# A change to a kernel

A Trainium2 kernel in Tile. Each change is traced through the code before it is run; then its result is given, and at the end why.

## The reference

~~~python
import numpy as np
import jax
import jax.numpy as jnp
def _softmax(x, axis=-1):
    return jax.nn.softmax(x, axis=axis)
def _gelu(x):
    return jax.nn.gelu(x, approximate=True)
def _silu(x):
    return jax.nn.silu(x)
def _sigmoid(x):
    return jax.nn.sigmoid(x)
def _layernorm(x, axis=-1, eps=1e-5):
    m = jnp.mean(x, axis=axis, keepdims=True)
    v = jnp.var(x, axis=axis, keepdims=True)
    return (x - m) / jnp.sqrt(v + eps)
def _scatter_add(tgt, idx, src, axis=0):
    return tgt.at[idx].add(src)
def _segment_sum(src, seg, n):
    return jax.ops.segment_sum(src, seg, n)
kernel_name = 'mk_adj_preln_d2_adj_256_2c36fb'
def setup_inputs(seed: int = 0):
    np.random.seed(seed)
    _w = jnp.asarray
    def _rec_inputs():
        import jax
        import jax.numpy as jnp
        _gk = jax.random.key(seed)
        x = -0.0005207 + 1.001 * jax.random.normal(jax.random.fold_in(_gk, 1), (16, 1024, 256), jnp.float32)
        _a = jax.random.bernoulli(jax.random.fold_in(_gk, 2), 0.015625, (16, 1024, 1024))
        _a = jnp.logical_or(_a, jnp.swapaxes(_a, -1, -2))
        _a = jnp.logical_or(_a, jnp.eye(1024, dtype=bool))
        adj = _a.astype(jnp.int32)
        return x, adj
    x, adj = _rec_inputs()
    def _L0_gnn_setup():
        import jax, jax.numpy as jnp
        import numpy as np
        B, N, D, H = (4, 2048, 256, 8)
        HD = D // H
        DFF = 4 * D
        EPS = 1e-05
        def layer_norm(x, gamma, beta):
            mu = jnp.mean(x, axis=-1, keepdims=True)
            var = jnp.mean(jnp.square(x - mu), axis=-1, keepdims=True)
            return (x - mu) * jax.lax.rsqrt(var + EPS) * gamma + beta
        key = jax.random.key(seed)
        ks = jax.random.split(key, 10)
        x = jax.random.normal(ks[0], (B, N, D), dtype=jnp.float32)
        adj = jax.random.randint(ks[1], (B, N, N), 0, 2).astype(jnp.int32)
        idx = jnp.arange(N)
        adj = adj.at[:, idx, idx].set(1)
        gamma1 = 1.0 + 0.02 * jax.random.normal(ks[2], (D,), dtype=jnp.float32)
        beta1 = 0.02 * jax.random.normal(ks[3], (D,), dtype=jnp.float32)
        gamma2 = 1.0 + 0.02 * jax.random.normal(ks[4], (D,), dtype=jnp.float32)
        beta2 = 0.02 * jax.random.normal(ks[5], (D,), dtype=jnp.float32)
        W1 = 0.02 * jax.random.normal(ks[6], (D, DFF), dtype=jnp.float32)
        b1 = 0.01 * jax.random.normal(ks[7], (DFF,), dtype=jnp.float32)
        W2 = 0.02 * jax.random.normal(ks[8], (DFF, D), dtype=jnp.float32)
        b2 = 0.01 * jax.random.normal(ks[9], (D,), dtype=jnp.float32)
        return {'x': x, 'adj_matrix': adj, 'gamma1': gamma1, 'beta1': beta1, 'gamma2': gamma2, 'beta2': beta2, 'W1': W1, 'b1': b1, 'W2': W2, 'b2': b2}
    _L0_gnn_all = _L0_gnn_setup()
    _L0_gnn_in = {k: v for k, v in _L0_gnn_all.items() if k in ('gamma1', 'beta1', 'gamma2', 'beta2', 'W1', 'b1', 'W2', 'b2', )}
    del _L0_gnn_all
    def _L1_gnn_setup():
        import jax, jax.numpy as jnp
        import numpy as np
        B, N, F_IN, F_OUT = (1, 8192, 256, 256)
        ALPHA = 0.2
        NEG_INF = -9000000000000000.0
        key = jax.random.key(seed)
        ks = jax.random.split(key, 8)
        feat = jax.random.normal(ks[0], (B, N, F_IN), dtype=jnp.float32)
        adj = jax.random.randint(ks[1], (B, N, N), 0, 2, dtype=jnp.int32)
        s = 1.414 * (6.0 / (F_IN + F_OUT)) ** 0.5
        W = jax.random.uniform(ks[2], (F_IN, F_OUT), minval=-s, maxval=s, dtype=jnp.float32)
        a_1 = jax.random.normal(ks[3], (F_OUT, 1), dtype=jnp.float32) * 0.1
        a_2 = jax.random.normal(ks[4], (F_OUT, 1), dtype=jnp.float32) * 0.1
        a_12 = jax.random.normal(ks[5], (F_OUT, F_OUT), dtype=jnp.float32) * (1.0 / F_OUT ** 0.5)
        W_1 = jax.random.uniform(ks[6], (F_IN, F_OUT), minval=-s, maxval=s, dtype=jnp.float32)
        W_2 = jax.random.uniform(ks[7], (F_IN, F_OUT), minval=-s, maxval=s, dtype=jnp.float32)
        return {'feat': feat, 'adj': adj, 'W': W, 'a_1': a_1, 'a_2': a_2, 'a_12': a_12, 'W_1': W_1, 'W_2': W_2}
    _L1_gnn_all = _L1_gnn_setup()
    _L1_gnn_in = {k: v for k, v in _L1_gnn_all.items() if k in ('W', 'a_1', 'a_2', 'a_12', 'W_1', 'W_2', )}
    del _L1_gnn_all
    return {
        "x": x,
        "adj": adj,
        "L0_gnn_gamma1": _L0_gnn_in["gamma1"],
        "L0_gnn_beta1": _L0_gnn_in["beta1"],
        "L0_gnn_gamma2": _L0_gnn_in["gamma2"],
        "L0_gnn_beta2": _L0_gnn_in["beta2"],
        "L0_gnn_W1": _L0_gnn_in["W1"],
        "L0_gnn_b1": _L0_gnn_in["b1"],
        "L0_gnn_W2": _L0_gnn_in["W2"],
        "L0_gnn_b2": _L0_gnn_in["b2"],
        "L1_gnn_W": _L1_gnn_in["W"],
        "L1_gnn_a_1": _L1_gnn_in["a_1"],
        "L1_gnn_a_2": _L1_gnn_in["a_2"],
        "L1_gnn_a_12": _L1_gnn_in["a_12"],
        "L1_gnn_W_1": _L1_gnn_in["W_1"],
        "L1_gnn_W_2": _L1_gnn_in["W_2"],
    }
def reference(x, adj, L0_gnn_gamma1, L0_gnn_beta1, L0_gnn_gamma2, L0_gnn_beta2, L0_gnn_W1, L0_gnn_b1, L0_gnn_W2, L0_gnn_b2, L1_gnn_W, L1_gnn_a_1, L1_gnn_a_2, L1_gnn_a_12, L1_gnn_W_1, L1_gnn_W_2):
    import jax
    import jax.numpy as jnp
    def _L0_gnn_ref(x, adj_matrix, gamma1, beta1, gamma2, beta2, W1, b1, W2, b2):
        import jax, jax.numpy as jnp
        import numpy as np
        B, N, D, H = (4, 2048, 256, 8)
        HD = D // H
        DFF = 4 * D
        EPS = 1e-05
        def layer_norm(x, gamma, beta):
            mu = jnp.mean(x, axis=-1, keepdims=True)
            var = jnp.mean(jnp.square(x - mu), axis=-1, keepdims=True)
            return (x - mu) * jax.lax.rsqrt(var + EPS) * gamma + beta
        b_, n_, d_ = x.shape
        normed = layer_norm(x, gamma1, beta1)
        qkv = normed.reshape(b_, n_, H, HD).transpose(0, 2, 1, 3)
        scale = 1.0 / jnp.sqrt(jnp.asarray(HD, dtype=x.dtype))
        scores = jnp.einsum('bhqd,bhkd->bhqk', qkv, qkv) * scale
        mask = adj_matrix[:, None, :, :] > 0
        masked = jnp.where(mask, scores, -jnp.inf)
        attn = jax.nn.softmax(masked, axis=-1)
        out = jnp.einsum('bhqk,bhkd->bhqd', attn, qkv)
        out = out.transpose(0, 2, 1, 3).reshape(b_, n_, d_)
        x = x + out
        y = layer_norm(x, gamma2, beta2)
        mlp = jax.nn.gelu(y @ W1 + b1, approximate=False) @ W2 + b2
        return x + mlp
    def _L1_gnn_ref(feat, adj, W, a_1, a_2, a_12, W_1, W_2):
        import jax, jax.numpy as jnp
        import numpy as np
        B, N, F_IN, F_OUT = (1, 8192, 256, 256)
        ALPHA = 0.2
        NEG_INF = -9000000000000000.0
        h = jnp.matmul(feat, W)
        Ax = jnp.matmul(h, a_1)
        Ay = jnp.matmul(h, a_2)
        A_xy = jnp.matmul(jnp.matmul(h, a_12), jnp.swapaxes(h, 1, 2))
        logits = jnp.swapaxes(Ax, 1, 2) + Ay + A_xy
        e = jax.nn.leaky_relu(logits, negative_slope=ALPHA)
        e = jnp.where(adj > 0, e, NEG_INF)
        attention = jax.nn.softmax(e, axis=-1)
        h_prime = jnp.matmul(attention, feat)
        h_out = jnp.matmul(feat, W_1) + jnp.matmul(h_prime, W_2)
        return jax.nn.elu(h_out)
    h = jnp.maximum(_layernorm(x, axis=-1), 0.0)
    x = x + _L0_gnn_ref(h, adj, L0_gnn_gamma1, L0_gnn_beta1, L0_gnn_gamma2, L0_gnn_beta2, L0_gnn_W1, L0_gnn_b1, L0_gnn_W2, L0_gnn_b2)
    h = jnp.maximum(_layernorm(x, axis=-1), 0.0)
    x = x + _L1_gnn_ref(h, adj, L1_gnn_W, L1_gnn_a_1, L1_gnn_a_2, L1_gnn_a_12, L1_gnn_W_1, L1_gnn_W_2)
    return x
~~~

## The kernel

This version passes the check below. Parts that the changes do not touch are left out, as marked.

~~~python
import math
from contextlib import ExitStack
import concourse.bass as bass
import concourse.tile as tile
from concourse import mybir
from concourse.masks import make_identity
from concourse._compat import with_exitstack
F32 = mybir.dt.float32
BF16 = mybir.dt.bfloat16
I32 = mybir.dt.int32
AF = mybir.ActivationFunctionType
ALU = mybir.AluOpType
P = 128
EPS = 1e-5
NEG = -(2.0**53)
ALPHA = 0.2
@with_exitstack
def general_path(
    ctx: ExitStack,
    tc: tile.TileContext,
    x: bass.AP,
    adj: bass.AP,
# ... lines 23 to 37 left out
):
    nc = tc.nc
    B, N, D = x.shape
    DFF = W1.shape[1]
    H, HD = 8, D // 8
    SLOT = 64
    NT = N // P
    NPAIR = H // 2
    DC = D // P
    FC = DFF // P
    QW = 512
    NQH = N // QW
    TPH = QW // P
    SCALE = 1.0 / math.sqrt(HD)
    const = ctx.enter_context(tc.tile_pool(name="const", bufs=1))
    xp = ctx.enter_context(tc.tile_pool(name="xp", bufs=2))
    adjp = ctx.enter_context(tc.tile_pool(name="adjp", bufs=2))
    mqp = ctx.enter_context(tc.tile_pool(name="mqp", bufs=NT + 2))
    mkp = ctx.enter_context(tc.tile_pool(name="mkp", bufs=NT))
    bigp = ctx.enter_context(tc.tile_pool(name="bigp", bufs=3))
    midp = ctx.enter_context(tc.tile_pool(name="midp", bufs=5))
    rowp = ctx.enter_context(tc.tile_pool(name="rowp", bufs=5))
    tmpp = ctx.enter_context(tc.tile_pool(name="tmpp", bufs=2))
    smallp = ctx.enter_context(tc.tile_pool(name="smallp", bufs=3))
    psc = ctx.enter_context(tc.tile_pool(name="psc", bufs=3, space=bass.MemoryType.PSUM))
    psm = ctx.enter_context(tc.tile_pool(name="psm", bufs=2, space=bass.MemoryType.PSUM))
    def sc_tile(name):
        return psc.tile([P, 2, QW], F32, tag="sc", name=name)
    def ps_tile(shape, name, dtype=F32):
        return psm.tile(shape, dtype, tag="ps", name=name)
    def load_x():
        xt = xp.tile([P, NT, D], F32, tag="x", name=f"x_{b}")
        nc.sync.dma_start(xt, x[bass.ds(bi, 1)].rearrange("o (t p) d -> p (o t) d", p=P))
        return xt
    def load_mask(t):
        a = adjp.tile([P, N], I32, tag="adj", name=f"adj_{b}_{t}")
        nc.sync.dma_start(a, adj[bass.ds(bi, 1), t * P : (t + 1) * P, :].rearrange("o p k -> p (o k)"))
        m = mqp.tile([P, N], BF16, tag="mq", name=f"mq_{b}_{t}")
        nc.vector.tensor_scalar(m, a, 0.0, NEG, op0=ALU.is_le, op1=ALU.mult)
        return m
    ident = const.tile([P, P], F32, name="ident")
    make_identity(nc, ident)
    identb = const.tile([P, P], BF16, name="identb")
    nc.vector.tensor_copy(identb, ident)
    mhalf = const.tile([P, NT], F32, name="mhalf")
    nc.gpsimd.memset(mhalf, -0.5)
    def broadcast_row(src, name):
        t = const.tile([P, D], F32, name=name)
        nc.scalar.dma_start(t, bass.AP(tensor=src.tensor, offset=src.offset, ap=[[0, P], [1, D]]))
        return t
    def columns(src, n, name):
        t = const.tile([P, n], F32, name=name)
        nc.scalar.dma_start(t, bass.AP(tensor=src.tensor, offset=src.offset, ap=[[1, P], [P, n]]))
        return t
    def weight(src, name):
        k, n = src.shape
        t = const.tile([P, k // P, n], F32, name=name)
        nc.scalar.dma_start(t, src.rearrange("(c p) n -> p c n", p=P))
        return t
# ... lines 97 to 110 left out
    def norm_stats(src, nt, name):
        st = smallp.tile([P, nt, nc.vector.BN_STATS_DIM], F32, tag="st", name=f"st_{name}")
        mv = smallp.tile([P, nt, nc.vector.BN_AGGR_DIM], F32, tag="mv", name=f"mv_{name}")
        for t in range(nt):
            nc.vector.bn_stats(st[:, t, :], src[:, t, :])
            nc.vector.bn_aggr(mv[:, t, :], st[:, t, :])
        ve = smallp.tile([P, nt], F32, tag="ve", name=f"ve_{name}")
        nc.vector.tensor_scalar_add(ve, mv[:, :, 1], EPS)
        rs = smallp.tile([P, nt], F32, tag="rs", name=f"rs_{name}")
        nc.gpsimd.tensor_tensor(rs, ve, mhalf[:, :nt], op=ALU.pow)
        return mv, rs
    def normalize(dst, src, mv, rs, t):
        nc.vector.tensor_scalar(
            dst, src, mv[:, t, 0:1], rs[:, t : t + 1], op0=ALU.subtract, op1=ALU.mult
        )
    b = 0
    with tc.For_i(0, B, 1) as bi:
        xt = load_x()
        mq = [load_mask(t) for t in range(NT)]
        mv, rs = norm_stats(xt, NT, f"a{b}")
        h = midp.tile([P, NT, D], F32, tag="mid", name=f"h_{b}")
# ... lines 132 to 134 left out
        va = bigp.tile([P, NT, H, SLOT], F32, tag="big", name=f"va_{b}")
        nc.gpsimd.memset(va[:, :, :, HD:], 0.0)
        nc.gpsimd.memset(va[:, :, :, HD : HD + 1], 1.0)
        mv, rs = norm_stats(h, NT, f"b{b}")
        kT = bigp.tile([P, NPAIR, N], F32, tag="big", name=f"kT_{b}")
        for t in range(NT):
            nrm = tmpp.tile([P, D], F32, tag="w1", bufs=4, name=f"nrm_{b}_{t}")
# ... lines 142 to 154 left out
        qT = bigp.tile([P, NPAIR, N], F32, tag="big", name=f"qT_{b}")
        for t in range(NT):
            mx = smallp.tile([P, H], F32, tag="mx", name=f"mx_{b}_{t}")
# ... lines 158 to 181 left out
            bad = smallp.tile([P, H], F32, tag="bad", name=f"bad_{b}_{t}")
            nc.vector.tensor_scalar(bad, mx, 1.0e23, 0.0, op0=ALU.mult, op1=ALU.mult)
            qa = tmpp.tile([P, H, SLOT], F32, tag="w2", name=f"qa_{b}_{t}")
# ... lines 185 to 192 left out
        mk = []
        for kt in range(NT):
# ... lines 195 to 197 left out
            m = mkp.tile([P, N], BF16, tag="mk", name=f"mk_{b}_{kt}")
            nc.scalar.copy(m, pt.rearrange("p t q -> p (t q)"))
            mk.append(m)
        def scores(pr, qh, kt):
            sc = sc_tile(f"s2_{b}_{pr}_{qh}_{kt}")
            qs = slice(qh * QW, (qh + 1) * QW)
            for j in range(2):
                nc.tensor.matmul(sc[:, j, :], identb, mk[kt][:, qs], start=True, stop=False)
            for j in range(2):
                r = j * SLOT
                nc.tensor.matmul(
                    sc[:, j, :],
                    kT[r : r + HD + 1, pr, kt * P : (kt + 1) * P],
                    qT[r : r + HD + 1, pr, qs],
                    start=False,
                    stop=True,
                )
            e = rowp.tile([P, 2, QW], F32, tag="row", name=f"e_{b}_{pr}_{qh}_{kt}")
            nc.scalar.activation(e, sc, AF.Exp, scale=SCALE)
            return e
        o_ps = {}
        def weigh(pr, qh, kt, e):
            if kt == 0:
                o_ps[pr, qh] = ps_tile([P, QW], f"o_{b}_{pr}_{qh}")
            o = o_ps[pr, qh]
            for j in range(2):
                nc.tensor.matmul(
                    o[j * SLOT : (j + 1) * SLOT, :],
                    va[:, kt, 2 * pr + j, :],
                    e[:, j, :],
                    start=(kt == 0),
                    stop=(kt == NT - 1),
                )
            if kt < NT - 1:
                return
            os = tmpp.tile([P, QW], F32, tag="w2", name=f"os_{b}_{pr}_{qh}")
            nc.vector.tensor_copy(os, o)
            pt = ps_tile([P, TPH, 2, SLOT], f"pto_{b}_{pr}_{qh}")
            for t in range(TPH):
                nc.tensor.transpose(
                    pt[:, t].rearrange("p j s -> p (j s)"), os[:, t * P : (t + 1) * P], ident
                )
            rl = smallp.tile([P, TPH, 2], F32, tag="rl", name=f"rl_{b}_{pr}_{qh}")
            nc.vector.reciprocal(rl, pt[:, :, :, HD])
            ot = tmpp.tile([P, TPH, 2, HD], F32, tag="w1", bufs=4, name=f"ot_{b}_{pr}_{qh}")
            nc.vector.tensor_mul(
                ot, pt[:, :, :, :HD], rl.unsqueeze(3).to_broadcast([P, TPH, 2, HD])
            )
            hs = h[:, qh * TPH : (qh + 1) * TPH, pr * 2 * HD : (pr + 1) * 2 * HD]
            nc.gpsimd.tensor_add(hs, hs, ot.rearrange("p t j d -> p t (j d)"))
        units = [(pr, qh, kt) for pr in range(NPAIR) for qh in range(NQH) for kt in range(NT)]
        before = None
# ... lines 250 to 255 left out
        mv, rs = norm_stats(h, NT, f"c{b}")
        for qh in range(NQH):
            y = rowp.tile([P, TPH, D], F32, tag="row", name=f"y_{b}_{qh}")
            yT = midp.tile([P, DC, QW], F32, tag="mid", name=f"yT_{b}_{qh}")
# ... lines 260 to 276 left out
            hid = bigp.tile([P, FC, QW], F32, tag="big", name=f"hid_{b}_{qh}")
# ... lines 278 to 303 left out
        mv, rs = norm_stats(xt, NT, f"d{b}")
        fT = midp.tile([P, DC, N], F32, tag="mid", name=f"fT_{b}")
        for qh in range(NQH):
            ft = rowp.tile([P, TPH, D], F32, tag="row", name=f"ft_{b}_{qh}")
# ... lines 308 to 316 left out
        hT = midp.tile([P, DC, N], F32, tag="mid", name=f"hT_{b}")
        tT = midp.tile([P, DC, N], F32, tag="mid", name=f"tT_{b}")
        def project(dst, wt, src, name, bias=None):
            for oc in range(DC):
                pp = sc_tile(f"{name}_{b}_{oc}")
# ... lines 322 to 347 left out
        ay = smallp.tile([P, NT], F32, tag="ay", name=f"ay_{b}")
        nc.vector.tensor_copy(ay, pay)
        gw = midp.tile([P, NT, D], F32, tag="mid", name=f"gw_{b}")
        for t0 in range(0, NT, 2):
# ... lines 352 to 362 left out
        def logits(t):
            lp = sc_tile(f"lg_{b}_{t}")
            for dc in range(DC):
                for c in range(NQH):
                    nc.tensor.matmul(
                        lp[:, c, :],
                        tT[:, dc, t * P : (t + 1) * P],
                        hT[:, dc, c * QW : (c + 1) * QW],
                        start=(dc == 0),
                        stop=(dc == DC - 1),
                    )
            e = rowp.tile([P, N], F32, tag="row", name=f"e1_{b}_{t}")
            nc.scalar.activation(
                e, lp.rearrange("p c k -> p (c k)"), AF.Identity, bias=ay[:, t : t + 1]
            )
            m1 = smallp.tile([P, 3], F32, tag="m1", name=f"m1_{b}_{t}")
            nc.vector.tensor_tensor_reduce(
                e, e, mq[t], 1.0, -3.0e38, op0=ALU.add, op1=ALU.max, accum_out=m1[:, 0:1]
            )
            nc.vector.scalar_tensor_tensor(e, e, ALPHA, e, op0=ALU.mult, op1=ALU.max)
            nc.vector.scalar_tensor_tensor(
                m1[:, 1:2], m1[:, 0:1], ALPHA, m1[:, 0:1], op0=ALU.mult, op1=ALU.max
            )
            nc.vector.tensor_scalar_mul(m1[:, 2:3], m1[:, 1:2], -1.0)
            l1 = smallp.tile([P, 2], F32, tag="l1", name=f"l1_{b}_{t}")
            nc.scalar.activation(e, e, AF.Exp, bias=m1[:, 2:3], accum_out=l1[:, 0:1])
            nc.vector.reciprocal(l1[:, 1:2], l1[:, 0:1])
            return e, l1
        def attend(t, e, l1):
            pt = sc_tile(f"ptp_{b}_{t}").rearrange("p c (k q) -> p (c k) q", q=P)
            for kt in range(NT):
                nc.tensor.transpose(pt[:, kt, :], e[:, kt * P : (kt + 1) * P], ident)
            pT = rowp.tile([P, NT, P], F32, tag="row", name=f"pT_{b}_{t}")
            nc.scalar.copy(pT[:, : NT // 2], pt[:, : NT // 2])
            nc.vector.tensor_copy(pT[:, NT // 2 :], pt[:, NT // 2 :])
            pf = ps_tile([P, D], f"pf_{b}_{t}")
            for dc in range(DC):
                nc.tensor.matmul(
                    pf,
                    fT[:, dc, t * P : (t + 1) * P],
                    wo1[:, dc, :],
                    start=(dc == 0),
                    stop=(dc == DC - 1),
                )
            z = tmpp.tile([P, D], F32, tag="w1", bufs=4, name=f"z_{b}_{t}")
            nc.scalar.copy(z, pf)
            pa = ps_tile([P, D], f"pa_{b}_{t}")
            for kt in range(NT):
                nc.tensor.matmul(
                    pa, pT[:, kt, :], gw[:, kt, :], start=(kt == 0), stop=(kt == NT - 1)
                )
            nc.vector.scalar_tensor_tensor(z, pa, l1[:, 1:2], z, op0=ALU.mult, op1=ALU.add)
            en = tmpp.tile([P, D], F32, tag="w1", bufs=4, name=f"en_{b}_{t}")
            nc.vector.tensor_scalar_min(en, z, 0.0)
            nc.scalar.activation(en, en, AF.Exp)
            nc.vector.tensor_scalar_add(en, en, -1.0)
            nc.vector.scalar_tensor_tensor(z, z, 0.0, en, op0=ALU.max, op1=ALU.add)
            nc.gpsimd.tensor_add(z, z, xt[:, t, :])
            nc.sync.dma_start(out[bass.ds(bi, 1), t * P : (t + 1) * P, :].rearrange("o p d -> p (o d)"), z)
        before = None
        for t in range(NT):
            e, l1 = logits(t)
            if before is not None:
                attend(*before)
            before = (t, e, l1)
        attend(*before)
@with_exitstack
def fast_path(
    ctx: ExitStack,
    tc: tile.TileContext,
    x: bass.AP,
    adj: bass.AP,
    gamma1: bass.AP,
    beta1: bass.AP,
# ... lines 437 to 449 left out
):
    nc = tc.nc
    B, N, D = x.shape
    DFF = W1.shape[1]
    H, HD = 8, D // 8
    GH = 4
    NG = H // GH
    NT = N // P
    DC = D // P
    FC = DFF // P
    QW = 512
    NQH = N // QW
    TPH = QW // P
    CW = 256
    NCH = N // CW
    TPC = CW // P
    SCALE = 1.0 / math.sqrt(HD)
    pool = lambda name, bufs, **kw: ctx.enter_context(tc.tile_pool(name=name, bufs=bufs, **kw))
    const = pool("const", 1)
    xap = pool("xap", 2)
    xbp = pool("xbp", NT + 2)
    adjp = pool("adjp", 2)
    mqp = pool("mqp", 2 * NT)
    mkp = pool("mkp", 2 * NT)
    hp = pool("hp", 2)
    vp = pool("vp", 1)
    midp = pool("midp", 3)
    ep = pool("ep", 4)
    lp1 = pool("lp1", 2)
    tmpp = pool("tmpp", 2)
    smallp = pool("smallp", 3)
    psc = pool("psc", 2, space=bass.MemoryType.PSUM)
    pso = pool("pso", 1, space=bass.MemoryType.PSUM)
    psm = pool("psm", 2, space=bass.MemoryType.PSUM)
    def ps_tile(shape, name, dtype=F32):
        return psm.tile(shape, dtype, tag="ps", name=name)
    def load_mask(b, t):
        m = mqp.tile([P, N], BF16, tag="mq", name=f"mq_{b}_{t}")
        for c in range(0, N, QW):
            a = adjp.tile([P, QW], I32, tag="adj", name=f"adj_{b}_{t}_{c}")
            nc.sync.dma_start(a, adj[b, t * P : (t + 1) * P, c : c + QW])
            nc.vector.tensor_scalar(m[:, c : c + QW], a, 0.0, NEG, op0=ALU.is_le, op1=ALU.mult)
        return m
    masks = {}
    def load_masks(b):
        masks[b] = []
        for t in range(NT):
            masks[b].append(load_mask(b, t))
            yield 0.0
    ident = const.tile([P, P], F32, name="ident")
    make_identity(nc, ident)
    identb = const.tile([P, P], BF16, name="identb")
    nc.vector.tensor_copy(identb, ident)
    ones = const.tile([P, HD], F32, name="ones")
    nc.gpsimd.memset(ones, 1.0)
    mhalf = const.tile([P, NT], F32, name="mhalf")
    nc.gpsimd.memset(mhalf, -0.5)
    def broadcast_row(src, name):
        t = const.tile([P, D], F32, name=name)
        nc.scalar.dma_start(t, bass.AP(tensor=src.tensor, offset=src.offset, ap=[[0, P], [1, D]]))
        return t
    def columns(src, n, name):
        t = const.tile([P, n], F32, name=name)
        nc.scalar.dma_start(t, bass.AP(tensor=src.tensor, offset=src.offset, ap=[[1, P], [P, n]]))
        return t
    def weight(src, name, pad=0):
        k, n = src.shape
        t = const.tile([P, k // P, n + pad], F32, name=name)
        nc.scalar.dma_start(t[:, :, :n], src.rearrange("(c p) n -> p c n", p=P))
        return t
# ... lines 520 to 531 left out
    wm = const.tile([P, DC, D], F32, name="wm")
    w_a1 = const.tile([P, DC], F32, name="w_a1")
    def staged(src, name):
        t = ep.tile([P, DC, D], F32, tag="e", name=name)
        nc.scalar.dma_start(t, src.rearrange("(c p) n -> p c n", p=P))
        return t
    def transposed(src, name):
        dst = ep.tile([P, DC, D], F32, tag="e", name=name)
        for oc in range(DC):
            pt = ps_tile([P, DC, P], f"p_{name}_{oc}")
            for ic in range(DC):
                nc.tensor.transpose(pt[:, ic, :], src[:, ic, oc * P : (oc + 1) * P], ident)
            nc.vector.tensor_copy(dst[:, oc, :], pt.rearrange("p c q -> p (c q)"))
        return dst
    def product(dst, lhs, rhs, n, name):
        for oc in range(DC):
            pp = ps_tile([P, n], f"p_{name}_{oc}")
            for kc in range(DC):
                nc.tensor.matmul(
                    pp,
                    lhs[:, kc, oc * P : (oc + 1) * P],
                    rhs[:, kc, :n],
                    start=(kc == 0),
                    stop=(kc == DC - 1),
                )
            nc.vector.tensor_copy(dst[:, oc, :], pp)
    wT = transposed(staged(W, "wl"), "wT")
    waT = transposed(staged(a_12, "wa"), "waT")
    wb = ep.tile([P, DC, D], F32, tag="e", name="wb")
    product(wb, waT, wT, D, "wb")
    product(wm, wT, wb, D, "wm")
    product(w_a1.unsqueeze(2), wT, a1c.unsqueeze(2), 1, "w_a1")
    product(wo2[:, :, D : D + 1], wT, a2c.unsqueeze(2), 1, "w_a2")
    nc.gpsimd.memset(wo2[:, :, D + 1 : D + 2], 0.0)
    def norm_stats(srcs, name):
        nt = len(srcs)
        st = smallp.tile([P, nt, nc.vector.BN_STATS_DIM], F32, tag="st", name=f"st_{name}")
        mv = smallp.tile([P, nt, nc.vector.BN_AGGR_DIM], F32, tag="mv", name=f"mv_{name}")
        for t in range(nt):
            nc.vector.bn_stats(st[:, t, :], srcs[t])
            nc.vector.bn_aggr(mv[:, t, :], st[:, t, :])
        ve = smallp.tile([P, nt], F32, tag="ve", name=f"ve_{name}")
        nc.vector.tensor_scalar_add(ve, mv[:, :, 1], EPS)
        rs = smallp.tile([P, nt], F32, tag="rs", name=f"rs_{name}")
        nc.gpsimd.tensor_tensor(rs, ve, mhalf[:, :nt], op=ALU.pow)
        return mv, rs
    def normalize(dst, src, mv, rs, t):
        nc.vector.tensor_scalar(
            dst, src, mv[:, t, 0:1], rs[:, t : t + 1], op0=ALU.subtract, op1=ALU.mult
        )
    hs = {}
    def prologue(b, st):
        h = hs[b] = hp.tile([P, NT, D], F32, tag="h", name=f"h_{b}")
        for t0 in range(0, NT, TPC):
            ts = range(t0, t0 + TPC)
            xa = xap.tile([P, TPC, D], F32, tag="xa", name=f"xa_{b}_{t0}")
            nc.sync.dma_start(
                xa, x[b, t0 * P : (t0 + TPC) * P, :].rearrange("(t p) d -> p t d", p=P)
            )
            mv, rs = norm_stats([xa[:, i, :] for i in range(TPC)], f"a{b}_{t0}")
            for i, t in enumerate(ts):
                normalize(h[:, t, :], xa[:, i, :], mv, rs, i)
                nc.scalar.activation(h[:, t, :], h[:, t, :], AF.Relu)
            yield 0.0
        va = st["va"] = vp.tile([P, NT, D], F32, tag="va", name=f"va_{b}")
        kT = st["kT"] = vp.tile([P, NG, N], F32, tag="kT", name=f"kT_{b}")
        for t0 in range(0, NT, TPC):
            mv, rs = norm_stats([h[:, t0 + i, :] for i in range(TPC)], f"b{b}_{t0}")
            for i in range(TPC):
                t = t0 + i
                nrm = tmpp.tile([P, D], F32, tag="w1", bufs=4, name=f"nrm_{b}_{t}")
                normalize(nrm, h[:, t, :], mv, rs, i)
                nc.gpsimd.tensor_mul(nrm, nrm, g1)
                nc.gpsimd.tensor_add(va[:, t, :], nrm, be1)
                pt = ps_tile([P, NG, P], f"ptk_{b}_{t}")
                for g in range(NG):
                    nc.tensor.transpose(pt[:, g, :], va[:, t, g * P : (g + 1) * P], ident)
                nc.scalar.copy(kT[:, :, t * P : (t + 1) * P], pt)
            yield 0.5
        yield from turn_masks(b, 0, st)
    def turn_masks(b, qh, st):
        for k0 in range(0, NT, 2):
            pt = ps_tile([P, 2, QW], f"ptm_{b}_{qh}_{k0}", BF16)
            for i in range(2):
                for t in range(TPH):
                    nc.tensor.transpose(
                        pt[:, i, t * P : (t + 1) * P],
                        masks[b][qh * TPH + t][:, (k0 + i) * P : (k0 + i + 1) * P],
                        identb,
                    )
            m = mkp.tile([P, 2, QW], BF16, tag="mk", bufs=NT, name=f"mk_{b}_{qh}_{k0}")
            nc.scalar.copy(m, pt)
            for i in range(2):
                st[qh, k0 + i] = m[:, i, :]
            yield 0.5
    def attention(b, st):
        va, kT, h = st["va"], st["kT"], hs[b]
        def scores(qh, g, kt):
            qs = slice(qh * QW, (qh + 1) * QW)
            sc = [
                psc.tile([P, 2, QW], F32, tag="sc", name=f"s_{b}_{g}_{qh}_{kt}_{i}")
                for i in range(2)
            ]
            for j in range(GH):
                r = slice(j * HD, (j + 1) * HD)
                nc.tensor.matmul(
                    sc[j // 2][:, j % 2, :],
                    kT[r, g, kt * P : (kt + 1) * P],
                    kT[r, g, qs],
                    start=True,
                    stop=True,
                )
            mb = st[qh, kt].unsqueeze(1).to_broadcast([P, 2, QW])
            es = []
            for i in range(2):
                e = ep.tile([P, 2, QW], F32, tag="e", name=f"e_{b}_{g}_{qh}_{kt}_{i}")
                nc.vector.tensor_tensor(e, sc[i], mb, op=ALU.add)
                nc.scalar.activation(e, e, AF.Exp, scale=SCALE)
                es.append(e)
            return es
        acc = {}
        def weigh(qh, g, kt, es):
            if kt == 0:
                acc[g, qh] = [
                    pso.tile([P, QW], F32, tag=n, name=f"{n}_{b}_{g}_{qh}") for n in ("o", "den")
                ]
            o, den = acc[g, qh]
            for dst, lhs in (
                (o, [va[:, kt, (g * GH + j) * HD : (g * GH + j + 1) * HD] for j in range(GH)]),
                (den, [ones] * GH),
            ):
                for j in range(GH):
                    nc.tensor.matmul(
                        dst[j * HD : (j + 1) * HD, :],
                        lhs[j],
                        es[j // 2][:, j % 2, :],
                        start=(kt == 0),
                        stop=(kt == NT - 1),
                    )
            if kt < NT - 1:
                return
            pts = []
            for src, n in ((den, "ds"), (o, "os")):
                c = tmpp.tile([P, QW], F32, tag="w2", bufs=3, name=f"{n}_{b}_{g}_{qh}")
                (nc.vector.tensor_copy if n == "os" else nc.scalar.copy)(c, src)
                pt = ps_tile([P, TPH, P], f"pt{n}_{b}_{g}_{qh}")
                for t in range(TPH):
                    nc.tensor.transpose(pt[:, t, :], c[:, t * P : (t + 1) * P], ident)
                pts.append(pt.rearrange("p t (j d) -> p t j d", d=HD))
            rl = smallp.tile([P, TPH, GH], F32, tag="rl", name=f"rl_{b}_{g}_{qh}")
            nc.vector.reciprocal(rl, pts[0][:, :, :, 0])
            ot = tmpp.tile([P, TPH, GH, HD], F32, tag="w2", bufs=3, name=f"ot_{b}_{g}_{qh}")
            nc.vector.tensor_mul(ot, pts[1], rl.unsqueeze(3).to_broadcast([P, TPH, GH, HD]))
            ho = h[:, qh * TPH : (qh + 1) * TPH, g * P : (g + 1) * P]
            nc.gpsimd.tensor_add(ho, ho, ot.rearrange("p t j d -> p t (j d)"))
        units = [(qh, g, kt) for qh in range(NQH) for g in range(NG) for kt in range(NT)]
        later = turn_masks(b, 1, st)
        before = None
        for i, u in enumerate(units):
            es = scores(*u)
            if before is not None:
                weigh(*before)
            before = (*u, es)
            if i % 2 == 1 and i >= 5:
                next(later, None)
            yield 3.0
        weigh(*before)
        yield 3.0
    def rest(b):
        h, mq = hs.pop(b), masks.pop(b)
        xt = []
        for t in range(NT):
            xt.append(xbp.tile([P, D], F32, tag="xb", name=f"xb_{b}_{t}"))
            nc.sync.dma_start(xt[t], x[b, t * P : (t + 1) * P, :])
        mv, rs = norm_stats([h[:, t, :] for t in range(NT)], f"c{b}")
        yield 1.0
        def expand(c):
            ts = range(c * TPC, (c + 1) * TPC)
            y = tmpp.tile([P, TPC, D], F32, tag="y", name=f"y_{b}_{c}")
            yT = tmpp.tile([P, DC, CW], F32, tag="yT", name=f"yT_{b}_{c}")
            for i, t in enumerate(ts):
                normalize(y[:, i, :], h[:, t, :], mv, rs, t)
                nc.gpsimd.tensor_add(h[:, t, :], h[:, t, :], b2r)
                nc.gpsimd.tensor_add(xt[t], xt[t], h[:, t, :])
            pt = ps_tile([P, DC, CW], f"pty_{b}_{c}")
            for dc in range(DC):
                for i in range(TPC):
                    nc.tensor.transpose(
                        pt[:, dc, i * P : (i + 1) * P], y[:, i, dc * P : (dc + 1) * P], ident
                    )
            for dc in range(DC):
                nc.vector.tensor_scalar(
                    yT[:, dc, :],
                    pt[:, dc, :],
                    g2[:, dc : dc + 1],
                    be2[:, dc : dc + 1],
                    op0=ALU.mult,
                    op1=ALU.add,
                )
            yield 0.5
            hid = midp.tile([P, FC, CW], F32, tag="mid", name=f"hid_{b}_{c}")
            for f0 in range(0, FC, 2):
                ph = ps_tile([P, 2, CW], f"ph_{b}_{c}_{f0}")
                for i in range(2):
                    for dc in range(DC):
                        nc.tensor.matmul(
                            ph[:, i, :],
                            w1[:, dc, (f0 + i) * P : (f0 + i + 1) * P],
                            yT[:, dc, :],
                            start=(dc == 0),
                            stop=(dc == DC - 1),
                        )
                nc.vector.tensor_tensor(
                    hid[:, f0 : f0 + 2, :],
                    ph,
                    b1c[:, f0 : f0 + 2].unsqueeze(2).to_broadcast([P, 2, CW]),
                    op=ALU.add,
                )
                yield 1.7
            nc.scalar.activation(hid, hid, AF.Gelu)
            return hid
        def contract(c, hid):
            for i in range(TPC):
                t = c * TPC + i
                po = ps_tile([P, D], f"po_{b}_{t}")
                for f in range(FC):
                    nc.tensor.matmul(
                        po,
                        hid[:, f, i * P : (i + 1) * P],
                        w2[:, f, :],
                        start=(f == 0),
                        stop=(f == FC - 1),
                    )
                    if f == FC // 2 - 1:
                        yield 1.7
                nc.vector.tensor_add(xt[t], po, xt[t])
                yield 1.7
        before = None
        for c in range(NCH):
            hid = yield from expand(c)
            if before is not None:
                yield from contract(*before)
            before = (c, hid)
        yield from contract(*before)
        mv, rs = norm_stats(xt, f"d{b}")
        fT = midp.tile([P, DC, N], F32, tag="mid", name=f"fT_{b}")
        for c in range(NCH):
            ft = tmpp.tile([P, TPC, D], F32, tag="y", name=f"ft_{b}_{c}")
            pt = ps_tile([P, DC, CW], f"ptf_{b}_{c}")
            for i in range(TPC):
                t = c * TPC + i
                normalize(ft[:, i, :], xt[t], mv, rs, t)
                for dc in range(DC):
                    nc.tensor.transpose(
                        pt[:, dc, i * P : (i + 1) * P], ft[:, i, dc * P : (dc + 1) * P], ident
                    )
            nc.scalar.activation(fT[:, :, c * CW : (c + 1) * CW], pt, AF.Relu)
            yield 0.5
        tT = midp.tile([P, DC, N], F32, tag="mid", name=f"tT_{b}")
        for qh in range(NQH):
            for oc in range(DC):
                pp = ps_tile([P, QW], f"ptT_{b}_{oc}_{qh}")
                for dc in range(DC):
                    nc.tensor.matmul(
# ... lines 796 to 806 left out
                )
                yield 1.7
        gw = midp.tile([P, NT, D + 2], F32, tag="gw", bufs=1, name=f"gw_{b}")
        for t in range(NT):
            pg = ps_tile([P, D + 2], f"pg_{b}_{t}")
            for dc in range(DC):
                nc.tensor.matmul(
# ... lines 814 to 818 left out
                )
            nc.scalar.copy(gw[:, t, :], pg)
            yield 0.9
        def logits(t):
            e = lp1.tile([P, N], F32, tag="e1", name=f"e1_{b}_{t}")
            for c in range(NQH):
                lg = ps_tile([P, QW], f"lg_{b}_{t}_{c}")
                for dc in range(DC):
                    nc.tensor.matmul(
                        lg,
                        tT[:, dc, t * P : (t + 1) * P],
                        fT[:, dc, c * QW : (c + 1) * QW],
                        start=(dc == 0),
                        stop=(dc == DC - 1),
                    )
                nc.scalar.activation(
                    e[:, c * QW : (c + 1) * QW], lg, AF.Identity, bias=gw[:, t, D : D + 1]
                )
                yield 1.7
            m1 = smallp.tile([P, 3], F32, tag="m1", name=f"m1_{b}_{t}")
            nc.vector.tensor_tensor_reduce(
                e, e, mq[t], 1.0, -3.0e38, op0=ALU.add, op1=ALU.max, accum_out=m1[:, 0:1]
            )
            nc.vector.scalar_tensor_tensor(e, e, ALPHA, e, op0=ALU.mult, op1=ALU.max)
            nc.vector.scalar_tensor_tensor(
                m1[:, 1:2], m1[:, 0:1], ALPHA, m1[:, 0:1], op0=ALU.mult, op1=ALU.max
            )
            nc.vector.tensor_scalar_mul(m1[:, 2:3], m1[:, 1:2], -1.0)
            l1 = smallp.tile([P, 2], F32, tag="l1", name=f"l1_{b}_{t}")
            nc.scalar.activation(e, e, AF.Exp, bias=m1[:, 2:3], accum_out=l1[:, 0:1])
            nc.vector.reciprocal(l1[:, 1:2], l1[:, 0:1])
            return e, l1
        def attend(t, e, l1):
            z = tmpp.tile([P, D], F32, tag="w1", bufs=4, name=f"z_{b}_{t}")
            pf = ps_tile([P, D], f"pf_{b}_{t}")
            for dc in range(DC):
                nc.tensor.matmul(
                    pf,
                    fT[:, dc, t * P : (t + 1) * P],
                    wo1[:, dc, :],
                    start=(dc == 0),
                    stop=(dc == DC - 1),
                )
            nc.scalar.copy(z, pf)
            pTs = []
            for k0 in range(0, NT, TPH):
                pt = ps_tile([P, TPH, P], f"ptp_{b}_{t}_{k0}")
                for i in range(TPH):
                    nc.tensor.transpose(pt[:, i, :], e[:, (k0 + i) * P : (k0 + i + 1) * P], ident)
                pT = lp1.tile([P, TPH, P], F32, tag="pT", bufs=3, name=f"pT_{b}_{t}_{k0}")
                nc.scalar.copy(pT, pt)
                pTs.append(pT)
            yield 1.7
            pa = ps_tile([P, D], f"pa_{b}_{t}")
            for kt in range(NT):
                nc.tensor.matmul(
                    pa,
                    pTs[kt // TPH][:, kt % TPH, :],
                    gw[:, kt, :D],
                    start=(kt == 0),
                    stop=(kt == NT - 1),
                )
                if kt == TPH - 1:
                    yield 1.7
            nc.vector.scalar_tensor_tensor(z, pa, l1[:, 1:2], z, op0=ALU.mult, op1=ALU.add)
            en = tmpp.tile([P, D], F32, tag="w1", bufs=4, name=f"en_{b}_{t}")
            nc.vector.tensor_scalar_min(en, z, 0.0)
            nc.scalar.activation(en, en, AF.Exp)
            nc.vector.tensor_scalar_add(en, en, -1.0)
            nc.vector.scalar_tensor_tensor(z, z, 0.0, en, op0=ALU.max, op1=ALU.add)
            nc.gpsimd.tensor_add(z, z, xt[t])
            nc.sync.dma_start(out[b, t * P : (t + 1) * P, :], z)
            yield 1.7
        before = None
        for t in range(NT):
            e, l1 = yield from logits(t)
            if before is not None:
                yield from attend(*before)
            before = (t, e, l1)
        yield from attend(*before)
    PROLOGUE, LAG = 0.1, 0.06
    A_US, B_US = 33 * 3.0, 148.0
    def stream_a():
        for b in range(B):
            st = {}
            for i, _ in enumerate(prologue(b, st)):
                yield b + PROLOGUE * i / 12
            loads = load_masks(b + 1) if b + 1 < B else iter(())
            done = 0.0
            for n, us in enumerate(attention(b, st)):
                done += us
                if n % 4 == 3:
                    next(loads, None)
                yield b + PROLOGUE + (1 - PROLOGUE) * done / A_US
            for _ in loads:
                pass
    def stream_b():
        for b in range(B):
            done = 0.0
            yield b + 1 + LAG
            for us in rest(b):
                done += us
                yield b + 1 + LAG + done / B_US
    for _ in load_masks(0):
        pass
    streams = [stream_a(), stream_b()]
    places = [next(s, None) for s in streams]
    while any(p is not None for p in places):
        i = min((p, i) for i, p in enumerate(places) if p is not None)[1]
        places[i] = next(streams[i], None)
BOUND = 72.0
def kernel_body(tc, x, adj, gamma1, beta1, *rest):
    nc = tc.nc
    D = x.shape[2]
    with tc.tile_pool(name="bound", bufs=1) as pool:
        r = pool.tile([1, 2, D], F32, name="bound_rows")
        for i, src in enumerate((gamma1, beta1)):
            nc.sync.dma_start(
                r[:, i, :], bass.AP(tensor=src.tensor, offset=src.offset, ap=[[0, 1], [1, D]])
            )
        m = pool.tile([1, 2], F32, name="bound_max")
        nc.vector.tensor_reduce(
            m, r, axis=mybir.AxisListType.X, op=ALU.max, apply_absolute_value=True
        )
        s = pool.tile([1, 1], F32, name="bound_sum")
        nc.vector.tensor_scalar_mul(s, m[:, 1:2], math.sqrt(32.0))
        nc.vector.scalar_tensor_tensor(s, m[:, 0:1], 16.0, s, op0=ALU.mult, op1=ALU.add)
        flag = pool.tile([1, 1], I32, name="bounded")
        nc.vector.tensor_scalar(
            flag, s, math.sqrt(BOUND * math.sqrt(32.0)), None, op0=ALU.is_le
        )
        bounded = nc.values_load(flag[0:1, 0:1], min_val=0, max_val=1)
    with tc.If(bounded > 0) as cond:
        fast_path(tc, x, adj, gamma1, beta1, *rest)
    with cond.Else():
        general_path(tc, x, adj, gamma1, beta1, *rest)
_INS = [
    "x", "adj", "L0_gnn_gamma1", "L0_gnn_beta1", "L0_gnn_gamma2", "L0_gnn_beta2",
    "L0_gnn_W1", "L0_gnn_b1", "L0_gnn_W2", "L0_gnn_b2",
    "L1_gnn_W", "L1_gnn_a_1", "L1_gnn_a_2", "L1_gnn_a_12", "L1_gnn_W_1", "L1_gnn_W_2",
]
def kernel(**inputs):
    import numpy as _np
    import concourse.bacc as _bacc
    import concourse.tile as _tile
    from concourse import mybir as _mybir
    from concourse.bass_utils import run_bass_kernel_spmd as _run
    nc = _bacc.Bacc("TRN2", target_bir_lowering=False, num_devices=1)
    arrays, args = {}, []
    for name in _INS:
        a = _np.ascontiguousarray(inputs[name])
        arrays[f"in_{name}_dram"] = a
        args.append(nc.dram_tensor(f"in_{name}_dram", a.shape, _mybir.dt.from_np(a.dtype), kind="ExternalInput").ap())
    shape = inputs["x"].shape
    args.append(nc.dram_tensor("out_0_dram", shape, _mybir.dt.float32, kind="ExternalOutput").ap())
# ... lines 974 to 978 left out
~~~

## The check

Each version is built for the chip and then run in the instruction-level simulator with its race detector on. The run must end, and the outputs must be finite and agree with the reference within bounds. A version can fail by a data race, a semaphore race, a deadlock, NaN or inf, wrong values, a read of memory that it has not written, or a refusal by the build. The simulator fills memory that was never written with NaN and refuses most reads of bytes that still belong to an earlier tile. Tile gives a tile its slot at its first write; tiles of one tag take their slots in the order in which the code first writes them, while other ready work may be reordered; a deadlock over slots is found when the kernel is built.

## Change 1, to the kernel above

~~~diff
--- before.py
+++ after.py
@@ -469,10 +469,10 @@
     xap = pool("xap", 2)
     xbp = pool("xbp", NT + 2)
     adjp = pool("adjp", 2)
-    mqp = pool("mqp", 2 * NT)
-    mkp = pool("mkp", 2 * NT)
+    mqp = pool("mqp", 2)
+    mkp = pool("mkp", 2)
     hp = pool("hp", 2)
-    vp = pool("vp", 1)
+    vp = pool("vp", 2)
     midp = pool("midp", 3)
     ep = pool("ep", 4)
     lp1 = pool("lp1", 2)
@@ -483,19 +483,13 @@
     psm = pool("psm", 2, space=bass.MemoryType.PSUM)
     def ps_tile(shape, name, dtype=F32):
         return psm.tile(shape, dtype, tag="ps", name=name)
-    def load_mask(b, t):
-        m = mqp.tile([P, N], BF16, tag="mq", name=f"mq_{b}_{t}")
+    def load_mask(b, t, tag, bufs):
+        m = mqp.tile([P, N], BF16, tag=tag, bufs=bufs, name=f"{tag}_{b}_{t}")
         for c in range(0, N, QW):
-            a = adjp.tile([P, QW], I32, tag="adj", name=f"adj_{b}_{t}_{c}")
+            a = adjp.tile([P, QW], I32, tag="adj", name=f"adj_{tag}_{b}_{t}_{c}")
             nc.sync.dma_start(a, adj[b, t * P : (t + 1) * P, c : c + QW])
             nc.vector.tensor_scalar(m[:, c : c + QW], a, 0.0, NEG, op0=ALU.is_le, op1=ALU.mult)
         return m
-    masks = {}
-    def load_masks(b):
-        masks[b] = []
-        for t in range(NT):
-            masks[b].append(load_mask(b, t))
-            yield 0.0
     ident = const.tile([P, P], F32, name="ident")
     make_identity(nc, ident)
     identb = const.tile([P, P], BF16, name="identb")
@@ -583,16 +577,16 @@
     def prologue(b, st):
         h = hs[b] = hp.tile([P, NT, D], F32, tag="h", name=f"h_{b}")
         for t0 in range(0, NT, TPC):
-            ts = range(t0, t0 + TPC)
             xa = xap.tile([P, TPC, D], F32, tag="xa", name=f"xa_{b}_{t0}")
             nc.sync.dma_start(
                 xa, x[b, t0 * P : (t0 + TPC) * P, :].rearrange("(t p) d -> p t d", p=P)
             )
             mv, rs = norm_stats([xa[:, i, :] for i in range(TPC)], f"a{b}_{t0}")
-            for i, t in enumerate(ts):
+            for i in range(TPC):
+                t = t0 + i
                 normalize(h[:, t, :], xa[:, i, :], mv, rs, i)
                 nc.scalar.activation(h[:, t, :], h[:, t, :], AF.Relu)
-            yield 0.0
+            yield
         va = st["va"] = vp.tile([P, NT, D], F32, tag="va", name=f"va_{b}")
         kT = st["kT"] = vp.tile([P, NG, N], F32, tag="kT", name=f"kT_{b}")
         for t0 in range(0, NT, TPC):
@@ -603,27 +597,26 @@
                 normalize(nrm, h[:, t, :], mv, rs, i)
                 nc.gpsimd.tensor_mul(nrm, nrm, g1)
                 nc.gpsimd.tensor_add(va[:, t, :], nrm, be1)
+            yield
+            for i in range(TPC):
+                t = t0 + i
                 pt = ps_tile([P, NG, P], f"ptk_{b}_{t}")
                 for g in range(NG):
                     nc.tensor.transpose(pt[:, g, :], va[:, t, g * P : (g + 1) * P], ident)
                 nc.scalar.copy(kT[:, :, t * P : (t + 1) * P], pt)
-            yield 0.5
-        yield from turn_masks(b, 0, st)
+            yield
     def turn_masks(b, qh, st):
-        for k0 in range(0, NT, 2):
-            pt = ps_tile([P, 2, QW], f"ptm_{b}_{qh}_{k0}", BF16)
-            for i in range(2):
-                for t in range(TPH):
-                    nc.tensor.transpose(
-                        pt[:, i, t * P : (t + 1) * P],
-                        masks[b][qh * TPH + t][:, (k0 + i) * P : (k0 + i + 1) * P],
-                        identb,
-                    )
-            m = mkp.tile([P, 2, QW], BF16, tag="mk", bufs=NT, name=f"mk_{b}_{qh}_{k0}")
-            nc.scalar.copy(m, pt)
-            for i in range(2):
-                st[qh, k0 + i] = m[:, i, :]
-            yield 0.5
+        m = st[qh] = mkp.tile([P, NT, QW], BF16, tag="mk", name=f"mk_{b}_{qh}")
+        ahead = load_mask(b, qh * TPH, "mqa", 2)
+        for t in range(TPH):
+            mq, ahead = ahead, None
+            if t + 1 < TPH:
+                ahead = load_mask(b, qh * TPH + t + 1, "mqa", 2)
+            yield
+            pt = ps_tile([P, NT, P], f"ptm_{b}_{qh}_{t}", BF16)
+            for kt in range(NT):
+                nc.tensor.transpose(pt[:, kt, :], mq[:, kt * P : (kt + 1) * P], identb)
+            nc.scalar.copy(m[:, :, t * P : (t + 1) * P], pt)
     def attention(b, st):
         va, kT, h = st["va"], st["kT"], hs[b]
         def scores(qh, g, kt):
@@ -641,7 +634,7 @@
                     start=True,
                     stop=True,
                 )
-            mb = st[qh, kt].unsqueeze(1).to_broadcast([P, 2, QW])
+            mb = st[qh][:, kt, :].unsqueeze(1).to_broadcast([P, 2, QW])
             es = []
             for i in range(2):
                 e = ep.tile([P, 2, QW], F32, tag="e", name=f"e_{b}_{g}_{qh}_{kt}_{i}")
@@ -685,32 +678,27 @@
             ho = h[:, qh * TPH : (qh + 1) * TPH, g * P : (g + 1) * P]
             nc.gpsimd.tensor_add(ho, ho, ot.rearrange("p t j d -> p t (j d)"))
         units = [(qh, g, kt) for qh in range(NQH) for g in range(NG) for kt in range(NT)]
-        later = turn_masks(b, 1, st)
         before = None
-        for i, u in enumerate(units):
+        for u in units:
             es = scores(*u)
             if before is not None:
                 weigh(*before)
             before = (*u, es)
-            if i % 2 == 1 and i >= 5:
-                next(later, None)
-            yield 3.0
+            yield
         weigh(*before)
-        yield 3.0
     def rest(b):
-        h, mq = hs.pop(b), masks.pop(b)
+        h = hs.pop(b)
         xt = []
         for t in range(NT):
             xt.append(xbp.tile([P, D], F32, tag="xb", name=f"xb_{b}_{t}"))
             nc.sync.dma_start(xt[t], x[b, t * P : (t + 1) * P, :])
-        mv, rs = norm_stats([h[:, t, :] for t in range(NT)], f"c{b}")
-        yield 1.0
         def expand(c):
             ts = range(c * TPC, (c + 1) * TPC)
+            mv, rs = norm_stats([h[:, t, :] for t in ts], f"c{b}_{c}")
             y = tmpp.tile([P, TPC, D], F32, tag="y", name=f"y_{b}_{c}")
             yT = tmpp.tile([P, DC, CW], F32, tag="yT", name=f"yT_{b}_{c}")
             for i, t in enumerate(ts):
-                normalize(y[:, i, :], h[:, t, :], mv, rs, t)
+                normalize(y[:, i, :], h[:, t, :], mv, rs, i)
                 nc.gpsimd.tensor_add(h[:, t, :], h[:, t, :], b2r)
                 nc.gpsimd.tensor_add(xt[t], xt[t], h[:, t, :])
             pt = ps_tile([P, DC, CW], f"pty_{b}_{c}")
@@ -773,14 +761,14 @@
                 yield from contract(*before)
             before = (c, hid)
         yield from contract(*before)
-        mv, rs = norm_stats(xt, f"d{b}")
         fT = midp.tile([P, DC, N], F32, tag="mid", name=f"fT_{b}")
         for c in range(NCH):
+            mv, rs = norm_stats(xt[c * TPC : (c + 1) * TPC], f"d{b}_{c}")
             ft = tmpp.tile([P, TPC, D], F32, tag="y", name=f"ft_{b}_{c}")
             pt = ps_tile([P, DC, CW], f"ptf_{b}_{c}")
             for i in range(TPC):
                 t = c * TPC + i
-                normalize(ft[:, i, :], xt[t], mv, rs, t)
+                normalize(ft[:, i, :], xt[t], mv, rs, i)
                 for dc in range(DC):
                     nc.tensor.transpose(
                         pt[:, dc, i * P : (i + 1) * P], ft[:, i, dc * P : (dc + 1) * P], ident
@@ -819,7 +807,7 @@
                 )
             nc.scalar.copy(gw[:, t, :], pg)
             yield 0.9
-        def logits(t):
+        def logits(t, mq):
             e = lp1.tile([P, N], F32, tag="e1", name=f"e1_{b}_{t}")
             for c in range(NQH):
                 lg = ps_tile([P, QW], f"lg_{b}_{t}_{c}")
@@ -837,7 +825,7 @@
                 yield 1.7
             m1 = smallp.tile([P, 3], F32, tag="m1", name=f"m1_{b}_{t}")
             nc.vector.tensor_tensor_reduce(
-                e, e, mq[t], 1.0, -3.0e38, op0=ALU.add, op1=ALU.max, accum_out=m1[:, 0:1]
+                e, e, mq, 1.0, -3.0e38, op0=ALU.add, op1=ALU.max, accum_out=m1[:, 0:1]
             )
             nc.vector.scalar_tensor_tensor(e, e, ALPHA, e, op0=ALU.mult, op1=ALU.max)
             nc.vector.scalar_tensor_tensor(
@@ -890,28 +878,25 @@
             nc.sync.dma_start(out[b, t * P : (t + 1) * P, :], z)
             yield 1.7
         before = None
+        mq = load_mask(b, 0, "mqb", 3)
         for t in range(NT):
-            e, l1 = yield from logits(t)
+            ahead = load_mask(b, t + 1, "mqb", 3) if t + 1 < NT else None
+            e, l1 = yield from logits(t, mq)
+            mq = ahead
             if before is not None:
                 yield from attend(*before)
             before = (t, e, l1)
         yield from attend(*before)
-    PROLOGUE, LAG = 0.1, 0.06
-    A_US, B_US = 33 * 3.0, 148.0
+    LAG = -0.2
+    B_US = 148.0
+    def spread(pieces, n, start, end):
+        yield start
+        for i, _ in enumerate(pieces):
+            yield start + (end - start) * (i + 1) / n
+    states = [{} for _ in range(B + 1)]
     def stream_a():
         for b in range(B):
-            st = {}
-            for i, _ in enumerate(prologue(b, st)):
-                yield b + PROLOGUE * i / 12
-            loads = load_masks(b + 1) if b + 1 < B else iter(())
-            done = 0.0
-            for n, us in enumerate(attention(b, st)):
-                done += us
-                if n % 4 == 3:
-                    next(loads, None)
-                yield b + PROLOGUE + (1 - PROLOGUE) * done / A_US
-            for _ in loads:
-                pass
+            yield from spread(attention(b, states[b]), 32, b, b + 1)
     def stream_b():
         for b in range(B):
             done = 0.0
@@ -919,9 +904,14 @@
             for us in rest(b):
                 done += us
                 yield b + 1 + LAG + done / B_US
-    for _ in load_masks(0):
-        pass
-    streams = [stream_a(), stream_b()]
+    def stream_c():
+        for b in range(B):
+            yield from spread(prologue(b, states[b]), 12, b - 0.6, b - 0.05)
+    def stream_m():
+        for b in range(B):
+            for qh in range(NQH):
+                yield from spread(turn_masks(b, qh, states[b]), 4, b + 0.5 * qh - 0.4, b + 0.5 * qh - 0.03)
+    streams = [stream_a(), stream_b(), stream_c(), stream_m()]
     places = [next(s, None) for s in streams]
     while any(p is not None for p in places):
         i = min((p, i) for i, p in enumerate(places) if p is not None)[1]
~~~

### Trace

1. The hunks, in order.
- Pools: `mqp` and `mkp` drop to 2 bufs, `vp` rises to 2 (tags `va`, `kT`).
- `load_mask` takes `tag` and `bufs`; `masks` and `load_masks` go.
- `prologue`: bare yields; the `ptk` transposes move to a second loop after a yield; `turn_masks` is no longer called from it.
- `turn_masks`: one `mk` tile [128, 8, 512] bf16 per `qh`, stored as `st[qh]`; masks on tag `mqa` (2); PSUM `pt` [128, 8, 128] bf16.
- `scores` reads `st[qh][:, kt, :]`.
- `attention` loses `later` and the yield after the last `weigh`.
- `rest` loses `masks.pop`, the early `norm_stats` and `yield 1.0`; `expand` calls `norm_stats` per chunk, index `i`.
- The `d` statistics become per chunk.
- `logits` takes `mq`; tag `mqb` (3), one tile ahead.
- Schedule: `LAG` goes from 0.06 to -0.2; `spread`, `states`, `stream_c`, `stream_m` are new.

2. Sizes. N=1024, D=256: NT=8, TPC=2, TPH=4, NQH=2, NG=2, NCH=4. `units` has 32 entries, which matches `n=32`. `prologue` yields 4 + 2·4 = 12 times, matching `n=12`. `turn_masks` yields 4 times, matching `n=4`.

3. The driver. It advances the stream with the smallest place. The work after a yield is traced when that yielded place is the minimum. First places: a=0, b=0+1-0.2=0.8, c=-0.6, m=-0.4.

4. Does `hs[b]` exist when `attention` and `rest` need it? `prologue(0)` runs at places -0.6 + 0.0458·i; its twelfth piece is traced at -0.096, before stream a begins at 0. `attention` binds `h = hs[b]` at place b, and `hs.pop(b)` comes at b+0.8. `hs[b+1]` is set at b+0.4 under another key. No missing name here.

5. Does `st[qh]` get written before `scores` reads it? `turn_masks(b,0)` runs from b-0.4; the yield sits before the transposes, so the copy for t=3 is traced on resuming at b-0.03. That precedes unit 0 at place b. For qh=1: start b+0.1, last copy at b+0.47; unit 16, the first with qh=1, is traced at b+16/32 = b+0.5. Both reads follow all four `nc.scalar.copy(m[:, :, t*P:(t+1)*P], pt)`.

6. Mask layout. `pt[:, kt, :]` is the transpose of query tile `qh*4+t`, key block kt: partitions are keys, columns queries. The copy puts it at `m[:, kt, t*128:(t+1)*128]`, so `m[:, kt, :]` is [128 keys, 512 queries], the form `sc` has. `pt` is 8·128·2 = 2048 bytes, one bank. The Trainium skill, PSUM, says a 2-byte transpose lands correctly when runs are even and start on a 4-byte boundary; 128 elements at offsets of 256 bytes satisfy that.

7. Slots of `mqa`, `mqb`, `mk`. `mqa`: tile t+1 is loaded while tile t waits; tile t+2 is written after the transposes of t are traced, so 2 are live. `mqb`: t and t+1 live of 3. `mk`: mk(b,0) first written at about b-0.31, last read in unit 15 at b+0.47; mk(b,1) written from b+0.19, read to b+0.97; mk(b+1,0) written from b+0.69 takes the slot mk(b,0) gave up. Two suffice.

8. Slots of `va`, `kT`, `h`. va(b+1) is written from b+0.58 while va(b) is in use: 2 of 2. h(b+1) is written from b+0.4; h(b-1) was last read in `expand(3)` of `rest(b-1)`. That stream starts at b-0.2 and step 9 places its last expand near b-0.03, so two slots hold. SBUF: masks go from 32+16 KiB to 10+16 KiB, `vp` grows by 16 KiB; the net is a fall of 6 KiB.

9. When does `rest(b)` read `h`? With `yield 1.0` gone, the advance at place b+0.8 runs the `xt` loads and all of `expand(0)` up to `yield 0.5`. Each expand costs 0.5 + 4·1.7 = 7.3; each contract 2·2·1.7 = 6.8. Start offsets: expand(0) 0, expand(1) 7.3, expand(2) 7.3+7.3+6.8 = 21.4, expand(3) 35.5. Divided by 148 and added to 0.8: 0.800, 0.849, 0.945, 1.040. So expand(3) lies at b+1.04, which corrects step 8: the last read of h(b-1) is near b+0.04, still before b+0.4.

10. When does `attention(b)` write `h`? `nc.gpsimd.tensor_add(ho, ho, ot...)` runs in `weigh` at kt=7, which trails by one unit. Unit u is traced at b+u/32.
- (qh0,g0): with unit 8, at 0.25, tiles 0-3, columns 0-127.
- (qh0,g1): with unit 16, at 0.5, tiles 0-3, columns 128-255.
- (qh1,g0): with unit 24, at 0.75, tiles 4-7, columns 0-127.
- (qh1,g1): the final `weigh(*before)`, on resuming from place b+1.0, tiles 4-7, columns 128-255.

11. Does each expand follow the writes it needs? expand(0), tiles 0-1 at 0.800, and expand(1), tiles 2-3 at 0.849, follow 0.5. expand(3), tiles 6-7 at 1.040, follows 1.0. expand(2), tiles 4-5, is traced at 0.945: the last yield of `contract(0)` gives done=21.4, place 0.9446, while stream a stands at 31/32 = 0.969 or earlier. It therefore precedes the write at 1.0.

12. What follows from that order. Tile builds dependencies from the traced access order, so the reads in `expand(2)` see `h[:, 4:6, 128:256]` without the attention output of heads 4-7, and the later add waits behind them. `norm_stats([h[:, t, :] for t in ts])` gives wrong mean and variance, `y` is wrong in all columns, and `tensor_add(xt[t], xt[t], h[:, t, :])` adds an `h` that lacks the term. The add at 1.0 lands in `h` afterwards, and no printed line reads tiles 4-5 of it again. The bytes were written by `prologue`, so the read is legal, ordered and finite. The missing term is a softmax average of normalised rows with the diagonal included, of order 1. Rows 512-767 are wrong in every batch, and layer 1 spreads the error to other rows through `gw`.

13. Is this path taken? gamma1 ≈ 1 ± 0.06, beta1 ≈ ±0.06: s ≈ 17 + 0.34, against sqrt(72·5.657) = 20.2. `bounded` is 1 and `fast_path` runs.

14. Could a slot deadlock come first? Tiles that live across yields meet more streams now.
- `mv`/`rs` (3 slots): each new call is consumed before the next yield, in `prologue`, `expand` and the `fT` loop.
- `ps` (2 slots): `po` and `pa` stay open over one yield, in stream b only. Other streams' `ps` tiles open and close inside one piece, so one slot cycles. The last `weigh` writes two `pts`; the second needs the slot of the first or of an open `po` or `pa`, and the first is released only by `reciprocal`, which depends on the first alone. `rl` has free slots, and Tile may reorder ready work, so the chain clears.
- `w1` (4): one `z` held across yields, plus `nrm` or `en`.
- `mid` (3): fT(b-1) stays live until the last `attend` of `rest(b-1)` and tT(b-1) until its last `logits`, and stream b is sequential, so hid(b) follows them.
- `adj` (2): each tile is read in the line after its DMA.
Part of the `tT` and `gw` loops is left out; the printed lines show no cycle.

15. Weighing. Shapes, banks and slot counts close on the printed lines, and no access is unordered, since Tile adds the waits. A slot deadlock at build would be met earlier, but it is only possible and step 14 found no cycle. The early read in `expand(2)` at b+0.945 against the last `weigh` at b+1.0 is fixed by the trace order on every schedule. The forecast is a run that ends with finite but wrong outputs.

Verdict before the run: it gives wrong values (chance of passing: 4 in 100).

### Result

The version gave wrong values.

~~~text
output 0 (16, 1024, 256): relative error 1.713e-01 (under 2e-2 is asked for); farthest at (1, 687, 130): 4.861745834350586 for 12.864717483520508
~~~

## Trying a fix

Steps 10 to 12 found this fault: `expand(2)` is traced at b+0.945, before the final `weigh` at b+1.0. The message's farthest element (1, 687, 130) lies in tile 5, columns 128-255, which that `weigh` updates. `LAG = -0.2` sets it off; `expand(2)` must follow b+1.0.

~~~diff
--- before.py
+++ after.py
@@ -888,5 +888,5 @@
             before = (t, e, l1)
         yield from attend(*before)
-    LAG = -0.2
+    LAG = -0.12
     B_US = 148.0
     def spread(pieces, n, start, end):
~~~

`expand(0)` to `expand(3)` now start at b+0.880, 0.929, 1.025 and 1.120, each after its tiles' last attention add, at 0.5 or 1.0. The last read of `h` stays ahead of h(b+2) at b+1.4. The yields of `rest` total 140.4, so a batch ends near b+1.83, before the next starts at b+1.88. The risk is a changed interleaving of `ps`, `w1` and `adj` slots, or a small error hidden by the large one; neither looks likely. Chance of passing: 92 in 100.

The patched version passed the check.

The run confirms that starting `rest` later brings the outputs within bounds; the patched version was not run on a chip. The patch cures the fault, since `expand(2)` is now traced after the last `weigh`. It gives up part of the overlap: `rest(b)` begins at b+0.88 instead of b+0.8. The order rests on a margin of about 0.025 in the places. No other printed place needs mending.

## Why change 1 failed

The late add into tiles 4-5 is never read.

In the original kernel `LAG` was 0.06: `rest` began at b+1.06, after the last `weigh` at about b+0.973.

The wrong order is in the program itself, so a chip would compute the same wrong values (not run).

The trace in hindsight. Steps 9 to 12 decided it: the place of `expand(2)`, the place of the last `weigh`, and the rows and columns left without the term.

Step 8, "its last expand near b-0.03", is false: the place is b+0.04, as step 9 corrected.

Step 14 rested partly on the left-out `tT` and `gw` lines and on the scheduler reordering ready work. The build and the finished run settle the slot deadlock doubt and the SBUF space: neither stopped the changed version. The patched version passed with the same pools and slot counts, so the check met no second fault under its schedule.

To carry over. When a change moves the start or pace of generator streams that are interleaved at trace time, compute the place of each read of a shared tile and of the last write it needs, including work that trails the final yield. Tile orders conflicting accesses to a tile as they are traced, so a read placed too early, of bytes that an earlier step has written, gets the old values and raises no race.
